# A change to a kernel

A Trainium2 kernel in raw Bass. Each change is traced through the code before it is run; then its result is given, and at the end why.

## The inputs

The reference program's inputs, by name, type and shape:

~~~text
x: float32 [16, 112, 256]
ctx_1024: float32 [16, 375, 256]
fside_BxSxS2_0: float32 [16, 112, 375]
mask_BxSxS2_ik1: int32 [16, 112, 375]
g_xattn: float32 [1]
g_ffn: float32 [1]
L0_xattn_wq_k: float32 [256, 256]
L0_xattn_wq_b: float32 [256]
L0_xattn_wk_k: float32 [256, 256]
L0_xattn_wk_b: float32 [256]
L0_xattn_wv_k: float32 [256, 256]
L0_xattn_wv_b: float32 [256]
L0_xattn_wo_k: float32 [256, 256]
L0_xattn_wo_b: float32 [256]
L0_ffn_norm_weight: float32 [256]
L0_ffn_router_w: float32 [8, 256]
L0_ffn_sw1: float32 [256, 1024]
L0_ffn_sb1: float32 [1024]
L0_ffn_sw2: float32 [1024, 256]
L0_ffn_sb2: float32 [256]
L0_ffn_ew1: float32 [8, 256, 1024]
L0_ffn_eb1: float32 [8, 1024]
L0_ffn_ew2: float32 [8, 1024, 256]
L0_ffn_eb2: float32 [8, 256]
~~~

## The kernel

This version passes the check below. Parts that the changes do not touch are left out, as marked.

~~~python
from contextlib import ExitStack
import concourse.bass as bass
from concourse import mybir
F32, F16, I32 = mybir.dt.float32, mybir.dt.float16, mybir.dt.int32
ALU = mybir.AluOpType
ACT = mybir.ActivationFunctionType
AX = mybir.AxisListType
P = 128
B, S, D = 16, 112, 256
S2, H = 375, 16
DH = D // H
T = B * S
NT = T // P
NTP = 8
KC = 3
KP = S2 // KC
ND = D // P
E, F = 8, 1024
NF = F // P
W2_CUTS = 4
TILE = 256
ST = T // TILE
RT = (2 * T + E * (TILE - 1)) // TILE
ZEROS = B - 4
ZT = -(-(RT + 2) // ZEROS)
ROWS = ZT * ZEROS * TILE
assert ROWS >= (RT + 2) * TILE
RW = 2 * D + 4
YPAD = 4
YROWS = YPAD + 2 * T
SMALLS = 10
PROBS = 8
BIAS_TILES = 2
LEAD = 4
QB = 4
QC = B // QB
Q_TILES = [range(-(-c * QB * S // P), -(-(c + 1) * QB * S // P)) for c in range(QC)]
FIRST, OTHERS = slice(0, Q_TILES[0].stop), slice(Q_TILES[0].stop, NT)
W_ORDER = (1, 0, 2, 3)
HI, LO = 0, 1
PASSES = ((HI, HI), (HI, LO), (LO, HI))
QUAD = 4
ORDER = [h + d for h in range(0, H, 2 * QUAD) for d in (0, 2, 4, 6, 1, 3, 5, 7)]
SLOT = 64
STACK = 3 * DH
PAIR = SLOT + STACK
AT = 2 * QUAD
S2P = KC * P
BACK = 2
LN_EPS, RMS_EPS = 1e-5, 1e-8
BIG = 3.0e38
DOUBLES = NT // 2
PJ_FROM = 11
def flamingo_block(nc, x, ctx, gp, mask, g_xattn, g_ffn, wq, bq, wk, bk, wv, bv, wo, bo, nw, router,
                   sw1, sb1, sw2, sb2, ew1, eb1, ew2, eb2, out):
    x_rows = x.rearrange("b s d -> (b s) d")
    out_rows = out.rearrange("b s d -> (b s) d")
    k_scratch = nc.dram_tensor("k_scratch", (B, H, STACK, S2), F16, kind="Internal").ap()
    q_scratch = nc.dram_tensor("q_scratch", (H, STACK, T), F16, kind="Internal").ap()
    x_sent = nc.dram_tensor("x_sent", (ROWS, RW), F16, kind="Internal").ap()
    y_back = nc.dram_tensor("y_back", (YROWS, D), F32, kind="Internal").ap()
    with ExitStack() as st:
        def sb(name, shape, dt):
            return st.enter_context(nc.sbuf_tensor(name, shape, dt))
        def sem(name):
            return st.enter_context(nc.semaphore(name))
        x_sb = sb("x_sb", [P, NT, D], F32)
        xnT = sb("xnT", [P, 2, ND, T], F16)
        oT = xnT
        x2T = xnT
        qT_all = sb("qT", [P, max(2 * ND * T, NT * RW)], F16)
        qT = qT_all[:, 0:2 * ND * T].rearrange("p (a b t) -> p a b t", a=2, b=ND)
        xpair = qT_all[:, 0:NT * RW].rearrange("p (i c) -> p i c", i=NT)
        xwords = qT_all[:, 0:NT * RW].bitcast(F32).rearrange("p (i c) -> p i c", i=NT)[:, :, D:D + 2]
        arena = sb("arena", [P, H // 2 * T // 2], F32)
        QW = 2 * H * P // 2
        qb_words = arena[:, 0:QW]
        qb = qb_words.bitcast(F16).rearrange("p (a j e t) -> p a j e t", a=2, j=H // 2, e=2)
        probsT = arena[0:KP, QW:QW + AT * KC * S].rearrange("p (n c q) -> p n c q", n=AT, c=KC)
        hid32 = arena[:, 0:NF * TILE].rearrange("p (f n) -> p f n", f=NF)
        hid = arena[:, NF * TILE:2 * NF * TILE].bitcast(F16).rearrange("p (a f n) -> p a f n", a=2, f=NF)
        back = arena[:, 0:NT * 2 * D].rearrange("p (i c d) -> p i c d", i=NT, c=2)
        ARENA, XN2 = H // 2 * T // 2, H // 2 * T // 2 - 9 * D
        assert XN2 >= QW + AT * KC * S and (NT - 9) * D <= QW
        xn2 = [arena[:, at:at + D] for at in ((XN2 + i * D) % ARENA for i in range(NT))]
        kst_all = sb("kst", [P, H * S2], F16)
        kst = kst_all[:, :].rearrange("p (a j k) -> p a j k", a=2, j=H // 2)
        kT = sb("kT", [P, 2, ND, S2], F16)
        ctx_in = sb("ctx_in", [KP, 2, KC, D], F32)
        ctx_pair = sb("ctx_pair", [KP, 2, KC, D], F16)
        ctxT = sb("ctxT", [P, 2, ND, S2P], F16)
        mask_in = sb("mask_in", [S, 2, S2], I32)
        neg = sb("neg", [S, 2, S2], F32)
# ... lines 94 to 97 left out
        XT = 2 * ND * TILE
        xT = probs_all[:, :].bitcast(F16)[:, 0:2 * XT]
        negmax = sb("negmax", [S, 2, H], F32)
        rowsum = sb("rowsum", [S, 2, H], F32)
        rinv = sb("rinv", [S, H], F32)
        rrow = sb("rrow", [S, H, DH], F32)
        rT = sb("rT", [P, ND, S], F32)
        o32 = sb("o32", [P, ND, S], F32)
        wpair = sb("wpair", [P, 4, 2, ND, D], F16)
        bcol_in = sb("bcol_in", [4, P], F32)
        bcol = sb("bcol", [P, 4], F32)
        BV_ROWS = (0, 32)
        bv_in = sb("bv_in", [BV_ROWS[1] + 1, D], F32)
        bv_high = sb("bv_high", [BV_ROWS[1] + 1, D], F16)
        bv_rows = sb("bv_rows", [P, D], F16)
        bv_ones = sb("bv_ones", [P, P], F16)
        bo_bc = sb("bo_bc", [P, D], F32)
        nw_bc = sb("nw_bc", [P, D], F32)
        b1 = sb("b1", [P, NF, E + 1], F32)
        sb2_bc = sb("sb2_bc", [P, D], F32)
        b2_bc = kst_all[:, :].bitcast(F32)[:, 0:E * D].rearrange("p (e d) -> p e d", e=E)
        r_in = sb("r_in", [E, D], F32)
        routerT = sb("routerT", [P, 2, ND, E], F16)
        gates = sb("gates", [P, 2], F32)
        ident = sb("ident", [P, P], F32)
        ident16 = sb("ident16", [P, P], F16)
        tri = sb("tri", [P, P], F16)
        ones16 = sb("ones16", [P, P], F16)
        stats = sb("stats", [P, NT, 6], F32)
        mv = sb("mv", [P, NT, 2], F32)
        nrm = sb("nrm", [P, 8, NT], F32)
        rt = sb("rt", [P, 6, NT, E], F32)
        order = sb("order", [P, E], F32)
        before = sb("before", [P, 2, NTP + NT, E], F32)
        top = sb("top", [P, 10, NT], F32)
        count16 = sb("count16", [P, 3, NT, E], F16)
        est = sb("est", [P, 6, E + E], F32)
        est_i = sb("est_i", [P, 2, E], I32)
        tile_of = sb("tile_of", [P, E + 2], I32)
        token_row = sb("token_row", [P, NT], I32)
        words_in = sb("words_in", [P, TILE // P, RW - 2 * D], F16)
        words = words_in[:, :, :].bitcast(F32)
        dest = sb("dest", [P, TILE // P], I32)
        slots = sb("slots", [P, 2, NT], I32)
        w1s = sb("w1s", [P, ND, F], F32)
        w2s = sb("w2s", [P, NF, D], F32)
        wstage = w2s[:, :, :].rearrange("p (n c) d -> p n c d", n=4)
        b1_in = w1s[0:E + 1, 0]
        w1 = sb("w1", [P, 2, 2, ND, F], F16)
        w2 = sb("w2", [P, 2, 2, NF, D], F16)
        PAD = 2 * DH
        values_pad = [w[0:KP, 1].rearrange("p a n c -> p (a n c)").bitcast(F32)[:, 0:KC * (H + 1) * PAD].rearrange(
            "p (c n) -> p c n", c=KC) for w in (w1, w2)]
        xn = w1[:, 0].rearrange("p a c f -> p (a c f)").bitcast(F32).rearrange("p (i d) -> p i d", d=D)
        NX = 2 * ND * F // 2 // D
        y_sb = sb("y_sb", [P, TILE // P, D], F32)
        zero = y_sb[:, :, :].rearrange("p a d -> p (a d)").bitcast(F16)
        ps = st.enter_context(nc.psum_tensor("ps", [P, 8, 512], F32))
        SC, PT, OB, PR = (0, 1), (2, 3), (4, 5), (6, 7)
        PJ = (4, 6, 7)
        in_x, in_w = [sem(f"in_x{n}") for n in range(QC)], [sem(f"in_wa{n}") for n in range(4)]
        in_small, in_bias = sem("in_small"), sem("in_bias")
        in_ctx = [sem(f"in_ctx{p}") for p in range(2)]
        in_mask = [sem(f"in_mask{p}") for p in range(2)]
        in_gp = [sem(f"in_gp{p}") for p in range(2)]
        consts = sem("consts")
        dve_step, act_step = sem("dve_step"), sem("act_step")
        dve_ask, act_ask, act_gave = sem("dve_ask"), sem("act_ask"), sem("act_gave")
        w_hi, w_lo = sem("w_hi"), sem("w_lo")
        small_T, small_out = sem("small_T"), sem("small_out")
        xn_made, xn_T, xn_hi, xn_lo = sem("xn_made"), sem("xn_T"), sem("xn_hi"), sem("xn_lo")
        q_mm, q_hi, q_lo = sem("q_mm"), sem("q_hi"), sem("q_lo")
        q_out = [sem(f"q_out{c}") for c in range(QC)]
        q_in = [sem(f"q_in{p}") for p in range(2)]
        bo_made, resid = sem("bo_made"), sem("resid")
        neg_made, bias_rows, ctx_pad = sem("neg_made"), sem("bias_rows"), sem("ctx_pad")
        ctx_hi, ctx_lo = sem("ctx_hi"), sem("ctx_lo")
        prep_mm, prep_act, prep_lo = sem("prep_mm"), sem("prep_act"), sem("prep_lo")
# ... lines 176 to 195 left out
        w1_hi, w1_lo, w2_hi, w2_lo = sem("w1_hi"), sem("w1_lo"), sem("w2_hi"), sem("w2_lo")
        xT_in, words_sent = sem("xT_in"), sem("words_sent")
        h_mm, h_relu, h_hi, h_split = sem("h_mm"), sem("h_relu"), sem("h_hi"), sem("h_split")
        y_mm, y_made, y_out = sem("y_mm"), sem("y_made"), sem("y_out")
# ... lines 200 to 203 left out
        SC_FREE, PROBS_FREE, PT_FREE, AT_FREE, O_FREE, Y_FREE = 2, PROBS, 2, 2, 2, 16 * TILE // P
        def bank(n, rows, cols):
            return ps[0:rows, n, 0:cols]
        POOL_HEADS = (2, 6, 8, 12)
        NPOOL, NDVE = len(POOL_HEADS), H - len(POOL_HEADS)
        def by_pool(n):
            return sum(m <= n for m in POOL_HEADS)
        def by_dve(n):
            return n + 1 - by_pool(n)
        CTX0, CTX1, GP, KEYS0, KEYS1, VALUES2, VALUES01 = range(7)
        def prep_bank(p, use):
            return PR[(p + use) % 2]
        def turned_ctx(k, at):
            return ps[:, at, 0:KC * P].bitcast(F16).rearrange("p (a c n) -> p a c n", a=2, c=KC)
        def turned_sums(at):
            return ps[:, at, 256:256 + ND * S].rearrange("p (c q) -> p c q", c=ND)
        @block.sync
        def _(sp):
            w_of = (wq, wk, wv, wo)
            def load_x(n):
                tiles = slice(Q_TILES[n].start, Q_TILES[n].stop)
                rows = slice(tiles.start * P, tiles.stop * P)
                sp.dma_start(x_sb[:, tiles], x_rows[rows].rearrange("(i p) d -> p i d", p=P)).then_inc(in_x[n], 16)
            def load_attention_weights(n):
                sp.dma_start(wstage[:, n], w_of[n].rearrange("(c p) n -> p c n", p=P)).then_inc(in_w[n], 16)
            def load_context(b, p):
                sp.dma_start(ctx_in[:, p], ctx[bass.ds(b, 1)].rearrange("a (c p) d -> p (a c) d", p=KP)).then_inc(in_ctx[p], 16)
            def load_mask(b, p):
                sp.dma_start(mask_in[:, p], mask[bass.ds(b, 1)].rearrange("a q k -> q (a k)")).then_inc(in_mask[p], 16)
            def load_group_prob(b, p):
                sp.dma_start(gp_in[:, p], gp[bass.ds(b, 1)].rearrange("a q k -> q (a k)")).then_inc(in_gp[p], 16)
            load_x(0)
            load_attention_weights(W_ORDER[0])
# ... lines 237 to 260 left out
            def store_keys(b, m):
                high, low = sp.compute_val(7 * b + 1 + KEYS0 + m), sp.compute_val(2 * b + 1 + m)
                rows = k_scratch[bass.ds(b, 1), m * H // ND:(m + 1) * H // ND].rearrange("a h (d n) k -> (a h d) n k", n=3)
                sp.wait_ge(in_x[0], 16)
                sp.wait_ge(prep_act, high)
                sp.dma_start(rows[:, 0:2], kT[:, HI, m].unsqueeze(1).to_broadcast([P, 2, S2])).then_inc(k_out[m], 16)
                sp.wait_ge(in_x[0], 16)
                sp.wait_ge(prep_lo, low)
                sp.dma_start(rows[:, 2], kT[:, LO, m]).then_inc(k_out[m], 16)
            def stack_keys(b, p, m):
                stored = sp.compute_val(32 * b + 32)
                sp.wait_ge(in_x[0], 16)
                sp.wait_ge(k_out[m], stored)
                heads = k_scratch[bass.ds(b, 1), m * H // ND:(m + 1) * H // ND].rearrange("a h r k -> (a h) r k")
                for par in range(2):
                    lo, pairs = par * SLOT, slice(m * H // 2 // ND, (m + 1) * H // 2 // ND)
                    sp.dma_start(kst[lo:lo + STACK, p, pairs], heads.rearrange("(j e) r k -> e r j k", e=2)[par]
                                 ).then_inc(k_in[p][m], 16)
            def load_up(e):
                if e > 0:
                    sp.wait_ge(w1_lo, e + 1)
                sp.dma_start(w1s[:, :, :], ew1[e].rearrange("(c p) f -> p c f", p=P)).then_inc(in_w1, 16)
            def load_down(e):
                if e > 0:
                    sp.wait_ge(w2_lo, 1 + W2_CUTS * e)
                sp.dma_start(w2s[:, :, :], ew2[e].rearrange("(c p) d -> p c d", p=P)).then_inc(in_w2, 16)
            def store_queries(c):
                cols = slice(c * QB * S, (c + 1) * QB * S)
                for m in range(ND):
                    rows = q_scratch[m * H // ND:(m + 1) * H // ND, :, cols].rearrange("h (d n) t -> (h d) n t", n=3)
                    sp.wait_ge(q_hi, ND * c + m + 1)
                    sp.dma_start(rows[:, 0:3:2], qT[:, HI, m, cols].unsqueeze(1).to_broadcast([P, 2, QB * S])).then_inc(q_out[c], 16)
                    sp.wait_ge(q_lo, ND * c + m + 1)
                    sp.dma_start(rows[:, 1], qT[:, LO, m, cols]).then_inc(q_out[c], 16)
            def load_queries(b, p):
                for par in range(2):
                    sp.dma_start(qb[par * SLOT:par * SLOT + STACK, p, :, par, 0:S],
                                 q_scratch[:, :, bass.ds(b * S, S)].rearrange("(j e) r t -> e r j t", e=2)[par]).then_inc(q_in[p], 16)
            store_queries(0)
            for m in range(ND):
# ... lines 301 to 307 left out
            def send_zeros(t):
                sp.dma_start(x_sent[bass.ds(t * ZT * TILE, ZT * TILE)].rearrange("(a p) c -> p a c", p=P),
                             zero[:, 0:RW].unsqueeze(1).to_broadcast([P, ZT * TILE // P, RW])).then_inc(z_done, 16)
            def next_context(t, p):
                next_t = sp.compute_val(t + 1)
                sp.wait_ge(in_x[0], 16)
                sp.wait_ge(ctx_lo, next_t)
                load_context(t + 2, p)
            def next_mask(t, p):
                next_t = sp.compute_val(t + 1)
                sp.wait_ge(in_x[0], 16)
                sp.wait_ge(neg_made, next_t)
                load_mask(t + 2, p)
# ... lines 321 to 340 left out
                if isinstance(t, int) and t + 1 < QC:
                    store_queries(t + 1)
                if isinstance(t, int) and t + 1 == QC:
                    sp.wait_ge(small_T, 2)
                    sp.dma_start(w1s[:, :, :], sw1.rearrange("(c p) f -> p c f", p=P)).then_inc(in_w1, 16)
                if isinstance(t, int) and t == QC:
                    sp.wait_ge(w_lo, 4)
                    sp.dma_start(w2s[:, :, :], sw2.rearrange("(c p) d -> p c d", p=P)).then_inc(in_w2, 16)
                if more and not (isinstance(t, int) and t < 2):
                    send_zeros(t - 2)
            next_context(0, 0)
            next_mask(0, 0)
            for t in range(QC + 1):
                step(t, t % 2)
            for c in range(2, QC):
                sp.wait_ge(q_out[c], 64)
            with sp.Fori(QC // 2, B // 2 - 2) as i:
                step(2 * i + 1, 1)
                step(2 * i + 2, 0)
            send_zeros(B - 5)
            step(B - 3, 1, False)
            step(B - 2, 0, False)
            sp.wait_ge(w1_lo, 1)
            sp.wait_ge(w2_lo, 1)
            load_up(0)
            load_down(0)
            sp.wait_ge(av_made, H // QUAD * B + AT_FREE)
            sp.dma_start(b2_bc, eb2.partition_broadcast(P)).then_inc(in_b2, 16)
            load_up(1)
            load_down(1)
            def load_turned(r):
                to = sp.compute_val((r & 1) * XT)
                sp.dma_start_transpose(xT[:, bass.ds(to, XT)].rearrange("p (k n) -> p k n", n=TILE),
                                       x_sent[bass.ds(r * TILE, TILE), 0:2 * D]).then_inc(xT_in, 16)
            def load_words(r):
                sp.dma_start(words_in[:, :, :], x_sent[bass.ds(r * TILE, TILE), 2 * D:RW].rearrange("(a p) c -> p a c", p=P)).then_inc(words_sent, 16)
            sp.wait_ge(scattered, 16 * 2 * NT)
            load_turned(0)
            load_words(0)
            sp.wait_ge(xT_in, 16)
            load_turned(1)
            sp.wait_ge(tiles_made, 1)
            end = sp.value_load(tile_of[0:1, 0:1], min_val=0, max_val=RT)
            for e in range(E):
                first = end
                if e + 2 < E:
                    load_up(e + 2)
                    load_down(e + 2)
                end = sp.value_load(tile_of[0:1, e + 1:e + 2], min_val=e + 1, max_val=RT)
                with sp.Fori(first, end) as r:
                    used, landed, named = sp.compute_val(NF * r + NF * (ST + 1)), sp.compute_val(16 * r + 32), sp.compute_val(2 * r + 1)
                    sp.wait_ge(in_x[0], 16)
                    sp.wait_ge(h_mm, used)
                    sp.wait_ge(in_x[0], 16)
                    sp.wait_ge(xT_in, landed)
                    load_turned(r + 2)
                    sp.wait_ge(in_x[0], 16)
                    sp.wait_ge(dest_cmp, named)
                    load_words(r + 1)
            turned, sent = sp.compute_val(end * 16 + 32), sp.compute_val(end * 16 + 16)
            sp.wait_ge(in_x[0], 16)
            sp.wait_ge(xT_in, turned)
            sp.wait_ge(in_x[0], 16)
            sp.wait_ge(words_sent, sent)
            done = sp.compute_val(end * Y_FREE + Y_FREE)
            sp.wait_ge(in_x[0], 16)
            sp.wait_ge(y_out, done)
            for n in range(NT // BACK):
                sp.dma_start(back[:, n * BACK:(n + 1) * BACK].rearrange("p i c d -> p i (c d)"),
                             y_back[YPAD + n * BACK * 2 * P:YPAD + (n + 1) * BACK * 2 * P].rearrange("(i p c) d -> p i (c d)", p=P, c=2)
                             ).then_inc(back_in[n], 16)
            for n in range(NT // BACK):
                sp.wait_ge(mixed, (n + 1) * BACK)
                rows, tiles = slice(n * BACK * P, (n + 1) * BACK * P), slice(n * BACK, (n + 1) * BACK)
                sp.dma_start(out_rows[rows].rearrange("(i p) d -> p i d", p=P), x_sb[:, tiles]).then_inc(out_done, 16)
            sp.wait_ge(out_done, 16 * NT // BACK)
        @block.gpsimd
        def _(pool):
            pool.memset(ident[:, :], 0.0).then_inc(consts, 1)
            pool.wait_ge(consts, 1)
            pool.affine_select(out=ident[:, :], in_=ident[:, :], compare_op=ALU.not_equal, fill=1.0,
                               base=0, pattern=[[-1, P]], channel_multiplier=1).then_inc(consts, 1)
            pool.wait_ge(consts, 2)
            pool.tensor_copy(ident16[:, :], ident[:, :]).then_inc(consts, 1)
            pool.memset(ones16[:, :], 1.0).then_inc(consts, 1)
            pool.wait_ge(consts, 4)
            for w in (w1, w2):
                pool.memset(w[:, 1].rearrange("p a n c -> p (a n c)").bitcast(F32), 0.0).then_inc(pad_zero, 1)
            pool.wait_ge(pad_zero, 2)
            pool.memset(kst_all[32:64].bitcast(F32), 0.0).then_inc(gap_zero, 1)
            pool.wait_ge(gap_zero, 1)
            pool.memset(qb_words, 0.0).then_inc(gap_zero, 1)
            pool.memset(ctxT[:, :, :, S2:S2P], 0.0).then_inc(ctx_pad, 1)
            pool.memset(bv_rows[:, :], 0.0).then_inc(bias_rows, 1)
            pool.memset(bv_ones[:, :], 0.0).then_inc(bias_rows, 1)
            pool.wait_ge(bias_rows, 2)
            for n, row in enumerate(BV_ROWS):
                pool.memset(bv_ones[row:row + 1], 1.0).then_inc(bias_rows, 1)
                pool.wait_ge(bias_rows, n + 3)
            def make_neg(b, p, n):
                loaded = pool.compute_val(16 * n)
                pool.wait_ge(consts, 4)
                pool.wait_ge(in_mask[p], loaded)
                pool.tensor_scalar(neg[:, p], mask_in[:, p], 1.0e9, -1.0e9, ALU.mult, ALU.add).then_inc(neg_made, 1)
            def context_high(b, p, n, turned, chunks):
                loaded = pool.compute_val(16 * n)
                pool.wait_ge(consts, 4)
                pool.wait_ge(in_ctx[p], loaded)
                if turned is not None:
                    pool.wait_ge(prep_mm, turned)
                pool.tensor_copy(ctx_pair[:, HI, chunks], ctx_in[:, p, chunks]).then_inc(ctx_hi, chunks.stop - chunks.start)
            def context_low(b, p):
                now = pool.compute_val(KC * b + KC)
                pool.wait_ge(consts, 4)
                pool.wait_ge(ctx_hi, now)
                pool.tensor_tensor(ctx_pair[:, LO], ctx_in[:, p], ctx_pair[:, HI], ALU.subtract).then_inc(ctx_lo, 1)
            context_high(0, 0, 1, None, slice(0, KC))
            context_low(0, 0)
            make_neg(0, 0, 1)
            context_high(1, 1, 1, 2 + CTX1, slice(0, KC))
            context_low(1, 1)
            pool.memset(zero, 0.0).then_inc(sent_zero, 1)
            pool.wait_ge(sent_zero, 1)
            for a in range(TILE // P):
                pool.dma_start(y_back[2 * a:2 * a + 2], y_sb[0:2, 0]).then_inc(y_out, 16)
            pool.memset(tri[:, :], 0.0).then_inc(consts, 1)
            pool.wait_ge(consts, 5)
            pool.affine_select(out=tri[:, :], in_=tri[:, :], compare_op=ALU.is_ge, fill=1.0,
                               base=0, pattern=[[-1, P]], channel_multiplier=1).then_inc(consts, 1)
# ... lines 470 to 475 left out
            def times_group_prob(t, n, p, loaded=None):
                now = pool.compute_val(H * t + n + 1)
                pool.wait_ge(consts, 4)
                if loaded is not None:
                    loaded = pool.compute_val(16 * loaded)
                    pool.wait_ge(in_gp[p], loaded)
                pool.wait_ge(exp_made, now)
                pool.tensor_tensor(probs[:, n % PROBS], probs[:, n % PROBS], gp_in[:, p], ALU.mult).then_inc(gp_times, 1)
            def spread_inverse(t):
                now = pool.compute_val(t + 1)
                pool.wait_ge(consts, 4)
                pool.wait_ge(ri_made, now)
                if not (isinstance(t, int) and t == 0):
                    turned = pool.compute_val(t)
                    pool.wait_ge(rT_mm, turned)
                pool.tensor_copy(rrow[:, :, :], rinv[:, :].unsqueeze(2).to_broadcast([S, H, DH])).then_inc(rr_made, 1)
            def split_out(t):
                read, now = pool.compute_val(t + 1 + O_FREE), pool.compute_val(t + 1)
                cols = bass.ds(t * S, S)
                pool.wait_ge(consts, 4)
                pool.wait_ge(o_read, read)
                pool.tensor_copy(oT[:, HI, :, cols], o32[:, :, :]).then_inc(oT_hi, 1)
                pool.wait_ge(consts, 4)
                pool.wait_ge(oT_hi, now)
                pool.tensor_tensor(oT[:, LO, :, cols], o32[:, :, :], oT[:, HI, :, cols], ALU.subtract).then_inc(oT_lo, 1)
            SPLIT_FROM, W_CUTS = B - 5, 4
# ... lines 502 to 523 left out
            def add_out_bias(n):
                if n == 0:
                    pool.wait_ge(bo_made, 1)
                    pool.wait_ge(xn_made, NT)
                if n * BIAS_TILES < NT:
                    tiles = slice(n * BIAS_TILES, min((n + 1) * BIAS_TILES, NT))
                    pool.tensor_tensor(x_sb[:, tiles], x_sb[:, tiles],
                                       bo_bc[:, :].unsqueeze(1).to_broadcast([P, tiles.stop - tiles.start, D]), ALU.add).then_inc(resid, 1)
# ... lines 532 to 561 left out
            def split_down(n, p):
                pool.wait_ge(in_w2, 16 * n + 16)
                for k in range(W2_CUTS):
                    cut = slice(k * NF // W2_CUTS, (k + 1) * NF // W2_CUTS)
                    pool.tensor_copy(w2[:, p, HI, cut], w2s[:, cut]).then_inc(w2_hi, 1)
                    pool.wait_ge(w2_hi, 2 + W2_CUTS * (n - 1) + k)
                    pool.tensor_tensor(w2[:, p, LO, cut], w2s[:, cut], w2[:, p, HI, cut], ALU.subtract).then_inc(w2_lo, 1)
# ... lines 569 to 582 left out
            for i in range(NT):
                for j in range(2):
                    pool.indirect_dma_start(x_sent[:, :], bass.IndirectOffsetOnAxis(ap=slots[:, j, i:i + 1], axis=0),
                                            xpair[:, i], None).then_inc(scattered, 16)
            pool.wait_ge(h_split, NF // 2 * (ST - 2))
            split_down(1, 1)
            pool.wait_ge(tiles_made, 1)
            for e in range(E):
# ... lines 591 to 597 left out
                with pool.Fori(first, end) as r:
                    made = pool.compute_val(2 * r + 2 * ST + 4)
                    pool.wait_ge(consts, 4)
                    pool.wait_ge(y_made, made)
                    for a in range(TILE // P):
                        pool.indirect_dma_start(y_back[:, :], bass.IndirectOffsetOnAxis(ap=dest[:, a:a + 1], axis=0),
                                                y_sb[:, a], None).then_inc(y_out, 16)
        @block.scalar
        def _(act):
            def weights_high(n):
                act.wait_ge(in_w[n], 16)
                act.activation(wpair[:, n, HI], wstage[:, n], ACT.Copy, scale=0.25 if n == 0 else 1.0).then_inc(w_hi, 1)
            def turned_high(tiles):
                for i in tiles:
                    act.wait_ge(xn_T, i + 1)
                    act.activation(xnT[:, HI, :, i * P:(i + 1) * P], bank(i % 4, P, D).rearrange("p (c t) -> p c t", c=ND),
                                   ACT.Copy).then_inc(xn_hi, 1)
            def queries_high(c):
                for m in range(ND):
                    act.wait_ge(q_mm, ND * c + m + 1)
                    act.activation(qT[:, HI, m, c * QB * S:(c + 1) * QB * S], bank(OB[m], P, QB * S), ACT.Identity,
                                   bias=bcol[:, m:m + 1]).then_inc(q_hi, 1)
# ... lines 620 to 645 left out
            def head_columns(p, first, end):
                return values_pad[p][:, first:end, 0:H * PAD].rearrange("p c (h e) -> p c h e", h=H)[:, :, :, DH:PAD]
            def take_sums(t, at):
                act.wait_ge(rT_mm, t + 1)
                act.wait_ge(o_read, t + O_FREE)
                act.activation(rT[:, :, :], turned_sums(at), ACT.Copy).then_inc(rT_made, 1)
# ... lines 652 to 686 left out
            def copy_probs(t, n):
                act.wait_ge(pt_made, 16 * t + n + 1 + PROBS_FREE)
                act.wait_ge(av_made, H // QUAD * t + n // QUAD - 1 + AT_FREE)
                act.activation(probsT[:, n % AT], bank(PT[n % 2], KP, KC * S).rearrange("p (c q) -> p c q", c=KC), ACT.Copy).then_inc(pt_copied, 1)
            PIECES = {4: KEYS0, 6: KEYS1, 10: VALUES2, 14: VALUES01}
# ... lines 692 to 716 left out
            def center(tiles):
                for i in tiles:
                    act.wait_ge(x2_mean, i + 1)
                    act.activation(xn2[i], x_sb[:, i], ACT.Identity, bias=mv[:, i, 0:1], scale=-1.0).then_inc(n2_centered, 1)
            def normal_high(i):
                act.wait_ge(n2_made, i + 1)
                act.activation(xpair[:, i, 0:D], xn2[i], ACT.Copy, scale=nrm[:, 2, i:i + 1]).then_inc(n2_hi[0], 1)
            def turned(j):
                act.wait_ge(n2_T, 2 * j + 2)
                act.activation(x2T[:, :, :, 2 * j * P:2 * (j + 1) * P].rearrange("p a c t -> p (a c) t"),
                               ps[:, j % 4].bitcast(F16).rearrange("p (c t) -> p c t", t=2 * P), ACT.Copy).then_inc(n2_Ts, 1)
            act.activation(nrm[:, 5, FIRST], nrm[:, 2, FIRST], ACT.Sqrt)
            center(range(2 * (H - PJ_FROM) - 4))
# ... lines 730 to 740 left out
            def split_high(n, p):
                act.wait_ge(in_w1, 16 * n + 16)
                act.activation(w1[:, p, HI], w1s[:, :, :], ACT.Copy).then_inc(w1_hi, 1)
            def activate(i, e):
                for f in range(NF):
                    act.wait_ge(h_mm, NF * i + (f | 1) + 1)
                    act.activation(hid32[:, f], ps[:, f // 2 % 4, f % 2 * TILE:(f % 2 + 1) * TILE], ACT.Relu,
                                   bias=b1[:, f, e:e + 1]).then_inc(h_relu, 1)
                    if f % 2 == 1:
                        two = slice(f - 1, f + 1)
                        act.wait_ge(h_relu, NF * i + f + 1)
                        act.activation(hid[:, HI, two], hid32[:, two], ACT.Copy).then_inc(h_hi, 1)
# ... lines 753 to 769 left out
        def _(pe):
# ... lines 771 to 773 left out
            def turn_x(tiles):
                for i in tiles:
                    pe.wait_ge(xn_made, i + 1)
                    if i >= 4:
                        pe.wait_ge(xn_lo, i - 3)
                    for c in range(ND):
                        mm = pe.transpose(ps[:, i % 4, c * P:(c + 1) * P], xn[:, i % NX, c * P:(c + 1) * P], ident[:, :])
                    mm.then_inc(xn_T, 1)
            def queries(c):
                pe.wait_ge(w_lo, 2)
                pe.wait_ge(xn_hi, Q_TILES[c].stop)
                pe.wait_ge(xn_lo, Q_TILES[c].stop)
                for m in range(ND):
                    if c > 0:
                        pe.wait_ge(q_lo, ND * (c - 1) + m + 1)
                    parts = [(w, a, k) for k in range(ND) for w, a in PASSES]
                    for j, (w, a, k) in enumerate(parts):
                        mm = pe.matmul(bank(OB[m], P, QB * S), wpair[:, 0, w, k, m * P:(m + 1) * P],
                                       xnT[:, a, k, c * QB * S:(c + 1) * QB * S], start=(j == 0), stop=(j == len(parts) - 1))
                    mm.then_inc(q_mm, 1)
# ... lines 794 to 804 left out
                for a in range(2):
                    mm = pe.transpose(turned_ctx(k, at)[:, a, third, 0:KP], ctx_pair[:, a, third, k * P:(k + 1) * P], ident16[0:KP, 0:KP])
                if third == KC - 1:
                    mm.then_inc(prep_mm, 1)
            def keys(b, m, part, p, third):
                if third == 0:
                    if m == 0 and part == 0:
                        pe.wait_ge(prep_act, 7 * b + 1 + CTX1)
                    elif m == 1 and part == 0:
                        pe.wait_ge(prep_act, 7 * b + 1 + GP)
                    if part == 0 and isinstance(b, int) and b == 0 and m == 0:
                        pe.wait_ge(w_lo, 1)
                        pe.wait_ge(prep_act, 2 + CTX1)
                w, a = PASSES[third]
                mm = pe.matmul(bank(prep_bank(p, KEYS0 + m), P, S2), wpair[:, 1, w, part, m * P:(m + 1) * P], ctxT[:, a, part, 0:S2],
                               start=(part == 0 and third == 0), stop=(part == 1 and third == 2))
                if part == 1 and third == 2:
                    mm.then_inc(prep_mm, 1)
            def turn_gp(t, p, n, third):
                if third == 0:
                    pe.wait_ge(in_gp[p], 16 * n)
                    if isinstance(t, int) and t == B - 1:
                        pe.wait_ge(prep_act, 7 * t + 1 + VALUES01)
                    else:
                        pe.wait_ge(prep_act, 7 * t + 8 + CTX0)
                mm = pe.transpose(ps[0:KP, prep_bank(1 - p, GP), third * S:(third + 1) * S], gp_in[:, p, third * KP:(third + 1) * KP],
                                  ident[0:S, 0:S])
                if third == KC - 1:
                    mm.then_inc(prep_mm, 1)
            def vals(b, c, part, p, third):
                if part == 0 and third == 0:
                    if c == 2:
                        pe.wait_ge(prep_lo, 2 * b + 1)
                        if isinstance(b, int) and b == 0:
                            pe.wait_ge(w_lo, 5)
                            pe.wait_ge(ctx_pad, 1)
                    elif c == 0:
                        pe.wait_ge(prep_lo, 2 * b + 2)
                to = ps[:, prep_bank(p, VALUES2 if c == 2 else VALUES01), c % 2 * D:c % 2 * D + D]
                if part == 0 and third == 0:
                    pe.matmul(to, bv_ones[:, :], bv_rows[:, :], start=True, stop=False)
                a, w = PASSES[third]
                mm = pe.matmul(to, ctxT[:, a, part, c * KP:c * KP + P], wpair[:, 2, w, part], start=False, stop=(part == 1 and third == 2))
                if part == 1 and third == 2 and c > 0:
                    mm.then_inc(prep_mm, 1)
            def context_whole(b, k, p):
                for third in range(KC):
                    turn_ctx(b, k, p, third)
            def keys_whole(b, p):
                for m in range(ND):
                    for part in range(2):
                        for third in range(KC):
                            keys(b, m, part, p, third)
            def values_whole(b, p):
                for c in (2, 0, 1):
                    for part in range(2):
                        for third in range(KC):
                            vals(b, c, part, p, third)
            def group_prob_whole(t, p, n):
                for third in range(KC):
                    turn_gp(t, p, n, third)
            def turn_sums(t, at):
                pe.wait_ge(rr_made, t + 1 + O_FREE)
                for c in range(ND):
                    mm = pe.transpose(turned_sums(at)[:, c], rrow[:, c * H // ND:(c + 1) * H // ND].rearrange("q h d -> q (h d)"),
                                      ident[0:S, 0:S])
                mm.then_inc(rT_mm, 1)
            def scores(t, n, p, loaded=None):
                h = ORDER[n]
                if n % (H // ND) == 0:
                    pe.wait_ge(k_in[p][n // (H // ND)], loaded)
                if n == 0:
                    pe.wait_ge(q_in[p], loaded)
                pe.wait_ge(sc_read, 16 * t + n + 1)
                pe.matmul(bank(SC[n % 2], P, S2), qb[0:PAIR, p, h // 2, h % 2], kst[0:PAIR, p, h // 2], start=True, stop=True).then_inc(sc_made, 1)
# ... lines 880 to 1004 left out
            def route(i):
                pe.wait_ge(n2_Ts, i // 2 + 1)
                parts = [(a, w, k) for k in range(ND) for a in range(2) for w in range(2)]
                for j, (a, w, k) in enumerate(parts):
                    mm = pe.matmul(ps[:, PR[1], P + i * E:P + (i + 1) * E], x2T[:, a, k, i * P:(i + 1) * P], routerT[:, w, k],
                                   start=(j == 0), stop=(j == len(parts) - 1))
                mm.then_inc(rl_mm, 1)
            def turn_normal(i):
                pe.wait_ge(n2_hi[i % 2], i // 2 + 1)
                pe.wait_ge(n2_lo, i + 1)
                if i >= 8 and i % 2 == 0:
                    pe.wait_ge(n2_Ts, i // 2 - 3)
                to = ps[:, i // 2 % 4].bitcast(F16).rearrange("p (c t) -> p c t", t=2 * P)
                for c in range(2 * ND):
                    mm = pe.transpose(to[:, c, i % 2 * P:(i % 2 + 1) * P], xpair[:, i, c * P:(c + 1) * P], ident16[:, :])
                mm.then_inc(n2_T, 1)
            def hidden(p, rows, columns=range(NF)):
                for f in columns:
                    parts = [(w, a, k) for k in range(ND) for w, a in PASSES]
                    for j, (w, a, k) in enumerate(parts):
                        mm = pe.matmul(ps[:, f // 2 % 4, f % 2 * TILE:(f % 2 + 1) * TILE], w1[:, p, w, k, f * P:(f + 1) * P],
                                       rows(a, k), start=(j == 0), stop=(j == len(parts) - 1))
                    mm.then_inc(h_mm, 1)
            def shared_rows(i):
                return lambda a, k: x2T[:, a, k, bass.ds(i * TILE, TILE)]
            for i in range(NT):
                turn_normal(i)
# ... lines 1032 to 1039 left out
            def results(i, p):
                halves = range(TILE // P)
                for f in range(NF):
                    if f % 2 == 0:
# ... lines 1044 to 1052 left out
            def shared_tile(i):
                hidden(0, shared_rows(i))
                results(i, 0)
            def rank_pairs():
                pe.wait_ge(consts, 6)
                pe.wait_ge(cnt_made, 1)
                rk = bank(PR[1], P, NT * E)
                pe.matmul(rk, tri[:, :], count16[:, 0].rearrange("p i e -> p (i e)"), start=True, stop=False)
                pe.matmul(rk, ones16[:, :], count16[:, 1].rearrange("p i e -> p (i e)"), start=False, stop=True).then_inc(rank_mm, 1)
                pe.matmul(ps[:, PR[1], NT * E:(NT + 1) * E], ones16[:, :], count16[:, 2, 0], start=True, stop=True).then_inc(rank_mm, 1)
# ... lines 1063 to 1071 left out
            for e in range(E):
# ... lines 1073 to 1076 left out
                with pe.Fori(first, end) as r:
                    at = [pe.compute_val((r & 1) * XT + j * TILE) for j in range(2 * ND)]
                    turned = pe.compute_val(16 * r + 16)
                    pe.wait_ge(consts, 3)
                    pe.wait_ge(xT_in, turned)
                    hidden(p, lambda a, k: xT[:, bass.ds(at[a * ND + k], TILE)])
                    pe.wait_ge(w2_lo, 1 + W2_CUTS * (e + 1))
                    results(r + ST, p)
        @block.vector
        def _(dve):
            steps = [0]
            def then(ins):
                steps[0] += 1
                ins.then_inc(dve_step, 1)
                dve.wait_ge(dve_step, steps[0])
            def inverse_root(gave, some):
                dve.wait_ge(act_gave, gave)
                then(dve.reciprocal(nrm[:, 3, some], nrm[:, 1, some]))
                then(dve.tensor_tensor(nrm[:, 3, some], nrm[:, 3, some], nrm[:, 0, some], ALU.mult))
                then(dve.tensor_tensor(nrm[:, 3, some], nrm[:, 3, some], nrm[:, 1, some], ALU.add))
                then(dve.tensor_scalar(nrm[:, 3, some], nrm[:, 3, some], 0.5, None, ALU.mult))
                then(dve.reciprocal(nrm[:, 2, some], nrm[:, 3, some]))
            def take_stats(tiles):
                for i in tiles:
                    last = dve.bn_stats(stats[:, i], x_sb[:, i])
                then(last)
                for i in tiles:
                    last = dve.bn_aggr(mv[:, i], stats[:, i])
                then(last)
# ... lines 1106 to 1108 left out
            def weights_low(n):
                dve.wait_ge(w_hi, W_ORDER.index(n) + 1)
                if n == 0:
                    dve.scalar_tensor_tensor(wpair[:, 0, LO], wstage[:, 0], 0.25, wpair[:, 0, HI], ALU.mult, ALU.subtract).then_inc(w_lo, 1)
                else:
                    dve.tensor_tensor(wpair[:, n, LO], wstage[:, n], wpair[:, n, HI], ALU.subtract).then_inc(w_lo, 1)
            def norm_x(tiles):
                for i in tiles:
                    if i >= NX:
                        dve.wait_ge(xn_T, i - NX + 1)
                    dve.tensor_scalar(xn[:, i % NX], x_sb[:, i], mv[:, i, 0:1], nrm[:, 2, i:i + 1], ALU.subtract, ALU.mult).then_inc(xn_made, 1)
            def turned_low(tiles):
                for i in tiles:
                    dve.wait_ge(xn_hi, i + 1)
                    cols = slice(i * P, (i + 1) * P)
                    dve.tensor_tensor(xnT[:, LO, :, cols], bank(i % 4, P, D).rearrange("p (c t) -> p c t", c=ND),
                                      xnT[:, HI, :, cols], ALU.subtract).then_inc(xn_lo, 1)
            def queries_low(c):
                for m in range(ND):
                    dve.wait_ge(q_hi, ND * c + m + 1)
                    cols = slice(c * QB * S, (c + 1) * QB * S)
                    dve.scalar_tensor_tensor(qT[:, LO, m, cols], bank(OB[m], P, QB * S), bcol[:, m:m + 1], qT[:, HI, m, cols],
                                             ALU.add, ALU.subtract).then_inc(q_lo, 1)
            def keys_low(b, m, p):
                dve.wait_ge(prep_act, 7 * b + 1 + KEYS0 + m)
                dve.scalar_tensor_tensor(kT[:, LO, m], bank(prep_bank(p, KEYS0 + m), P, S2), bcol[:, 2 + m:3 + m], kT[:, HI, m],
                                         ALU.add, ALU.subtract).then_inc(prep_lo, 1)
# ... lines 1136 to 1169 left out
            def mask_scores(t, n, p):
                if n == 0:
                    dve.wait_ge(neg_made, t + 1)
                head = dve.compute_val(16 * t + n + 1)
                dve.wait_ge(neg_made, 1)
                dve.wait_ge(sc_made, head)
                dve.wait_ge(pt_made, head)
                dve.tensor_tensor_reduce(probs[:, n % PROBS], bank(SC[n % 2], S, S2), neg[:, p], -1.0, BIG, ALU.add, ALU.min,
                                         negmax[:, p, n:n + 1]).then_inc(sc_read, 1)
            def weigh(t, n, p):
                dve.wait_ge(pt_made, 16 * t + n + 1 + PROBS_FREE)
                dve.wait_ge(av_made, H // QUAD * t + n // QUAD - 1 + AT_FREE)
                if n == 0:
                    if isinstance(t, int) and t == B - 1:
                        dve.wait_ge(prep_act, 7 * B + 1)
                    else:
                        dve.wait_ge(prep_act, 7 * t + 8 + GP)
                dve.tensor_tensor(probsT[:, n % AT], bank(PT[n % 2], KP, KC * S).rearrange("p (c q) -> p c q", c=KC),
                                  gpT[:, p], ALU.mult).then_inc(pt_read, 1)
            def invert_sums(t, p):
                dve.wait_ge(exp_made, 16 * t + 16)
                if not (isinstance(t, int) and t == 0):
                    dve.wait_ge(rr_made, t + O_FREE)
                dve.reciprocal(rinv[:, :], rowsum[:, p]).then_inc(ri_made, 1)
            def divide(t, p):
                dve.wait_ge(av_made, H // QUAD * (t + 1) + AT_FREE)
                dve.wait_ge(rT_made, t + 1)
                if not (isinstance(t, int) and t == 0):
                    dve.wait_ge(oT_lo, t)
                dve.tensor_tensor(o32[:, :, :], bank(OB[p], P, ND * S).rearrange("p (c q) -> p c q", c=ND), rT[:, :, :],
                                  ALU.mult).then_inc(o_read, 1)
            for n in range(LEAD):
                mask_scores(0, n, 0)
            def tile_stats(i):
                dve.wait_ge(x2_made, i + 1)
                dve.bn_stats(stats[:, i], x_sb[:, i]).then_inc(x2_stats, 1)
            def tile_mean(i):
                dve.wait_ge(x2_stats, i + 1)
                dve.bn_aggr(mv[:, i], stats[:, i]).then_inc(x2_mean, 1)
            def take_projection(i):
                dve.wait_ge(pj_mm, i + 1)
                if i == 0:
                    dve.wait_ge(resid, -(-NT // BIAS_TILES))
                dve.scalar_tensor_tensor(x_sb[:, i], bank(PJ[i % 3], P, D), gates[:, 0:1], x_sb[:, i], ALU.mult, ALU.add).then_inc(x2_made, 1)
                if i >= 1:
                    tile_stats(i - 1)
                if i >= 2:
                    tile_mean(i - 2)
# ... lines 1218 to 1242 left out
            def negative_root():
                dve.wait_ge(x2_mean, NT)
                then(dve.tensor_scalar(nrm[:, 4], mv[:, :, 1], LN_EPS, 0.25 * RMS_EPS, ALU.add, ALU.mult))
                dve.scalar_tensor_tensor(nrm[:, 0], mv[:, :, 1], 0.25, nrm[:, 4], ALU.mult, ALU.add).then_inc(dve_ask, 1)
                dve.wait_ge(act_gave, 4)
                then(dve.reciprocal(nrm[:, 3], nrm[:, 1]))
                then(dve.tensor_tensor(nrm[:, 3], nrm[:, 3], nrm[:, 0], ALU.mult))
                then(dve.scalar_tensor_tensor(nrm[:, 3], nrm[:, 3], -1.0, nrm[:, 1], ALU.mult, ALU.subtract))
                dve.reciprocal(nrm[:, 2], nrm[:, 3]).then_inc(root_made, 1)
# ... lines 1252 to 1257 left out
            def normal_high(i):
                dve.wait_ge(n2_made, i + 1)
                dve.tensor_scalar(xpair[:, i, 0:D], xn2[i], nrm[:, 2, i:i + 1], None, ALU.mult).then_inc(n2_hi[1], 1)
            def normal_low(i):
                dve.wait_ge(n2_hi[i % 2], i // 2 + 1)
                dve.scalar_tensor_tensor(xpair[:, i, D:2 * D], xn2[i], nrm[:, 2, i:i + 1], xpair[:, i, 0:D],
                                         ALU.mult, ALU.subtract).then_inc(n2_lo, 1)
# ... lines 1265 to 1270 left out
            def spread(col):
                return col.unsqueeze(2).to_broadcast([P, NT, E])
            def choose(src, n):
                then(dve.tensor_reduce(top[:, n], src, AX.X, ALU.max))
                then(dve.tensor_tensor(rt[:, 3], src, spread(top[:, n]), ALU.is_equal))
                then(dve.tensor_tensor(rt[:, 3], rt[:, 3], order[:, :].unsqueeze(1).to_broadcast([P, NT, E]), ALU.mult))
                then(dve.tensor_reduce(top[:, 2 + n], rt[:, 3], AX.X, ALU.max))
                then(dve.tensor_tensor(rt[:, n], rt[:, 3], spread(top[:, 2 + n]), ALU.is_equal))
            def running(buf, n, pad, steps):
                for k in range(steps):
                    src, to = buf(k % 2), buf((k + 1) % 2)
                    then(dve.tensor_tensor(to[:, pad:pad + n], src[:, pad:pad + n], src[:, pad - 2 ** k:pad - 2 ** k + n], ALU.add))
            def choose_experts():
                dve.wait_ge(rl_mm, NT)
                dve.wait_ge(sum_zero, E + 3)
                choose(logit, 0)
                then(dve.scalar_tensor_tensor(rt[:, 2], rt[:, 0], -BIG, logit, ALU.mult, ALU.add))
                choose(rt[:, 2], 1)
                then(dve.tensor_tensor(before[:, 0, NTP:NTP + NT], rt[:, 0], rt[:, 1], ALU.add))
                then(dve.tensor_copy(count16[:, 0], before[:, 0, NTP:NTP + NT]))
                running(lambda k: before[:, k], NT, NTP, 4)
                then(dve.tensor_copy(count16[:, 1], before[:, 0, NTP - 1:NTP - 1 + NT]))
                dve.tensor_copy(count16[:, 2, 0], before[:, 0, NTP + NT - 1]).then_inc(cnt_made, 1)
                dve.tensor_copy(xwords[:, :, 1], top[:, 2]).then_inc(word_made, 1)
            def place_pairs():
                dve.wait_ge(rank_mm, 2)
                then(dve.tensor_scalar(est_i[:, 0, :], ps[:, PR[1], NT * E:(NT + 1) * E], 1.0, float(TILE - 1), ALU.max, ALU.add))
                then(dve.tensor_scalar(est_i[:, 1, :], est_i[:, 0, :], TILE.bit_length() - 1, None, ALU.arith_shift_right))
                then(dve.tensor_copy(est[:, 0, E:2 * E], est_i[:, 1, :]))
                running(lambda k: est[:, k], E, E, 3)
                dve.tensor_copy(tile_of[:, 0:E + 1], est[:, 1, E - 1:2 * E]).then_inc(tiles_made, 1)
                then(dve.tensor_scalar(est[:, 4, 0:E], est[:, 1, E - 1:2 * E - 1], float(TILE), None, ALU.mult))
                then(dve.tensor_tensor(rt[:, 4], bank(PR[1], P, NT * E).rearrange("p (i e) -> p i e", e=E),
                                       est[:, 4, 0:E].unsqueeze(1).to_broadcast([P, NT, E]), ALU.add))
# ... lines 1305 to 1309 left out
            def split_hidden(i):
                for g in range(NF // 2):
                    two = slice(2 * g, 2 * g + 2)
                    dve.wait_ge(h_hi, (NF // 2) * i + g + 1)
                    dve.tensor_tensor(hid[:, LO, two], hid32[:, two], hid[:, HI, two], ALU.subtract).then_inc(h_split, 1)
            def split_up_low(n, p):
                dve.wait_ge(w1_hi, n + 1)
                dve.tensor_tensor(w1[:, p, LO], w1s[:, :, :], w1[:, p, HI], ALU.subtract).then_inc(w1_lo, 1)
            def add_shared(i):
                two = bass.ds(2 * i, 2)
                dve.tensor_tensor(x_sb[:, two], x_sb[:, two], sb2_bc[:, :].unsqueeze(1).to_broadcast([P, 2, D]), ALU.add).then_inc(sb2_added, 1)
                dve.wait_ge(sb2_added, i + 1)
                for a in range(TILE // P):
                    dve.wait_ge(y_mm, 2 * i + a + 1)
                    row = bass.ds(2 * i + a, 1)
                    dve.scalar_tensor_tensor(x_sb[:, row].rearrange("p a d -> p (a d)"), ps[:, 4 + a, 0:D], gates[:, 1:2],
                                             x_sb[:, row].rearrange("p a d -> p (a d)"), ALU.mult, ALU.add).then_inc(y_made, 1)
            def weigh_pairs():
                dve.wait_ge(act_gave, 5)
                then(dve.tensor_scalar(top[:, 6:8], top[:, 6:8], 1.0, None, ALU.add))
                then(dve.reciprocal(top[:, 6:8], top[:, 6:8]))
                then(dve.tensor_tensor(top[:, 8], top[:, 6], top[:, 7], ALU.add))
                then(dve.tensor_scalar(top[:, 8], top[:, 8], 1e-6, None, ALU.add))
                then(dve.reciprocal(top[:, 9], top[:, 8]))
                then(dve.tensor_scalar(top[:, 9], top[:, 9], gates[:, 1:2], None, ALU.mult))
                then(dve.tensor_tensor(top[:, 6:8], top[:, 6:8], top[:, 9].unsqueeze(1).to_broadcast([P, 2, NT]), ALU.mult))
# ... lines 1336 to 1353 left out
            for e in range(E):
# ... lines 1355 to 1358 left out
                with dve.Fori(first, end) as r:
                    split_hidden(r + ST)
                    dve.wait_ge(words_sent, 16 * r + 16)
                    dve.wait_ge(y_out, r * Y_FREE + Y_FREE)
                    dve.scalar_tensor_tensor(dest[:, :], words[:, :, 1], float(E - e), words[:, :, 0], ALU.not_equal, ALU.add).then_inc(dest_cmp, 1)
                    dve.wait_ge(dest_cmp, 2 * r + 1)
                    dve.tensor_scalar(dest[:, 1:2], dest[:, 1:2], 2.0, None, ALU.max).then_inc(dest_cmp, 1)
                    for a in range(TILE // P):
                        dve.wait_ge(y_mm, 2 * r + 2 * ST + a + 1)
                        dve.tensor_tensor(y_sb[:, a], ps[:, 4 + a, 0:D], b2_bc[:, e], ALU.add).then_inc(y_made, 1)
# ... lines 1369 to 1373 left out
_INS = ['x', 'ctx_1024', 'fside_BxSxS2_0', 'mask_BxSxS2_ik1', 'g_xattn', 'g_ffn', 'L0_xattn_wq_k', 'L0_xattn_wq_b',
# ... lines 1375 to 1377 left out
_OUTS = [((B, S, D), 'float32')]
def kernel(**inputs):
# ... lines 1380 to 1385 left out
    for name in _INS:
        a = _np.ascontiguousarray(inputs[name])
        arrays[f"in_{name}_dram"] = a
        args.append(nc.dram_tensor(f"in_{name}_dram", a.shape, _mybir.dt.from_np(a.dtype), kind="ExternalInput").ap())
    for i, (shape, dtype) in enumerate(_OUTS):
        dt = _mybir.dt.from_np(_np.dtype(dtype))
        args.append(nc.dram_tensor(f"out_{i}_dram", shape, dt, kind="ExternalOutput").ap())
# ... lines 1393 to 1397 left out
~~~

## The check

Each version is built for the chip and then run in the instruction-level simulator with its race detector on. The run must end, and the outputs must be finite and agree with the reference within bounds. A version can fail by a data race, a semaphore race, a deadlock, NaN or inf, wrong values, a read of memory that it has not written, or a refusal by the build. The simulator fills memory that was never written with NaN and refuses most reads of bytes that still belong to an earlier tile.

## Change 1, to the kernel above

~~~diff
--- before.py
+++ after.py
@@ -25,7 +25,9 @@
 ZT = -(-(RT + 2) // ZEROS)
 ROWS = ZT * ZEROS * TILE
 assert ROWS >= (RT + 2) * TILE
-RW = 2 * D + 4
+WORDS = 4
+LINE = 32
+RW = -(-(2 * D + WORDS) // LINE) * LINE
 YPAD = 4
 YROWS = YPAD + 2 * T
 SMALLS = 10
@@ -135,7 +137,7 @@
         est_i = sb("est_i", [P, 2, E], I32)
         tile_of = sb("tile_of", [P, E + 2], I32)
         token_row = sb("token_row", [P, NT], I32)
-        words_in = sb("words_in", [P, TILE // P, RW - 2 * D], F16)
+        words_in = sb("words_in", [P, TILE // P, WORDS], F16)
         words = words_in[:, :, :].bitcast(F32)
         dest = sb("dest", [P, TILE // P], I32)
         slots = sb("slots", [P, 2, NT], I32)
@@ -373,7 +375,7 @@
                 sp.dma_start_transpose(xT[:, bass.ds(to, XT)].rearrange("p (k n) -> p k n", n=TILE),
                                        x_sent[bass.ds(r * TILE, TILE), 0:2 * D]).then_inc(xT_in, 16)
             def load_words(r):
-                sp.dma_start(words_in[:, :, :], x_sent[bass.ds(r * TILE, TILE), 2 * D:RW].rearrange("(a p) c -> p a c", p=P)).then_inc(words_sent, 16)
+                sp.dma_start(words_in[:, :, :], x_sent[bass.ds(r * TILE, TILE), 2 * D:2 * D + WORDS].rearrange("(a p) c -> p a c", p=P)).then_inc(words_sent, 16)
             sp.wait_ge(scattered, 16 * 2 * NT)
             load_turned(0)
             load_words(0)
~~~

### Trace

1. Hunks in order.
   - Hunk 1 replaces `RW = 2 * D + 4` with `WORDS = 4`, `LINE = 32` and a rounded `RW`. It reaches the shapes of `x_sent`, `qT_all`, `xpair` and `xwords`, and the width of `send_zeros`.
   - Hunk 2 sets the last dimension of `words_in` to `WORDS`.
   - Hunk 3 makes `load_words` read columns `2 * D:2 * D + WORDS`.
   - No semaphore, PSUM bank or loop changes.

2. Numbers. D = 256, so 2D + 4 = 516 becomes ceil(516/32)·32 = 544. A row goes from 1032 to 1088 bytes. T = 1792 and NT = 14. `max(2 * ND * T, NT * RW)` was max(7168, 7224) = 7224 and is now max(7168, 7616) = 7616 fp16 per partition. Growth is 784 bytes per partition, which is small, and part of the allocation list (lines 94 to 97) is left out, so no total is formed.

3. Do the float views still name the right columns? `xwords` bitcasts to 14 rows of 272 words and takes `D:D + 2` = 256:258, which are fp16 columns 512:516. `load_words` reads 512:516 of `x_sent`. `words_in` is [128, 2, 4] fp16, the same shape as before, and its bitcast gives 2 words. `words[:, :, 0]` and `words[:, :, 1]` therefore keep their meaning, and both sides of the DMA have shape [128, 2, 4].

4. Does the transposing load change? Its source is `x_sent[bass.ds(r * TILE, TILE), 0:2 * D]`: 256 rows by 512 fp16, with the pitch now 1088 bytes. The destination `xT` is unchanged. The Trainium skill asks for a 2-byte dtype, partitions in multiples of 16 and 32-byte SBUF alignment; none is broken by the pitch.

5. Is `send_zeros` still inside its source? `zero` is `y_sb` seen as fp16: 2·256·2 = 1024 columns. `zero[:, 0:RW]` takes 544, and all 1024 were set by `pool.memset(zero, 0.0)`. The destination is [128, ZT·2, 544], with the same row count. ROWS depends on neither `RW` nor `LINE`. This closes.

6. Who writes the padding, columns 516:544 of each `xpair` row? The printed writers are `xpair[:, i, 0:D]` (both `normal_high` functions), `xpair[:, i, D:2 * D]` (`normal_low`) and `xwords[:, :, 1]`. The view `xwords` can hold only columns 512:516. So nothing writes 516:544 under that name. Before the change columns 0:516 were the entire row.

7. Is the padding read? The scatter is `pool.indirect_dma_start(x_sent[:, :], ..., xpair[:, i], None)`, with `xpair[:, i]` spanning all 544 columns. Yes, twice for each of the 14 tiles.

8. Do older bytes lie beneath the padding? `xpair` aliases `qT_all`, whose first 7168 columns are `qT`; `queries_high` and `queries_low` fill that for both a, both m and all T columns.
   - i = 0: padding at 516:544, holding finite query data.
   - i = 6: row at 3264, padding at 3780:3808, finite.
   - i = 12: row 6528:7072, padding 7044:7072, below 7168, finite.
   - i = 13: row 7072:7616, padding 7588:7616, wholly above 7168.

   So 28 fp16, 56 bytes on each of 128 partitions, lie outside `qT` and outside every printed write. The old layout's last row was 6708:7224, covered fully by the normalised pair plus its words.

9. Could an initial fill cover the tail? The printed Pool memsets are `ident`, `ones16`, `w1` and `w2` halves, `kst_all[32:64]`, `qb_words`, the `ctxT` pad, `bv_rows`, `bv_ones`, `zero` and `tri`. None names `qT_all`. The left-out lines may hold other writes, but the diff adds none, and the old allocation ended at 7224, below these bytes.

10. Are the stale query bytes under rows 0 to 12 ordered before the scatter? `queries_low` waits on `q_hi` and runs on VectorE before the later routing work there, which the scatter follows through `slots`; part of that chain (`place_pairs`) is left out. No printed line opens a race.

11. Does the garbage reach a result? `load_turned` stops at column 512 and `load_words` at 516, so the 28 columns in `x_sent` are never consumed. Output values would be right. The harm is the read itself: at i = 13 the scatter's source includes never-written SBUF, which the check lists as a failure.

12. Forecast: alignment, views and zero rows hold. The one fault met is the scatter of `xpair[:, 13]`, reading columns 7588:7616 of `qT_all` that no printed line writes, on every schedule. The doubt is whether a DMA that only carries NaN padding to unread DRAM is refused, or is reported as NaN instead. An unwritten read is the expected failure.

Verdict before the run: it reads memory that it has not written, or goes out of bounds (chance of passing: 23 in 100).

### Result

The version read memory that it had not written, or went out of bounds.

~~~text
RuntimeError: Attempt to read data for sbuf tensor qT (id: 8) accessed memory that's partially uninitialized
~~~

## Trying a fix

Steps 8 and 12 found this: tensor `qT` in the message is `qT_all`, and its partially uninitialized bytes are columns 7588:7616, the padding of `xpair[:, 13]`, scattered whole. Only that last padding needs an ordered initial write; the wider pitch can stay.

~~~diff
--- before.py
+++ after.py
@@ -464,4 +464,6 @@
             pool.memset(zero, 0.0).then_inc(sent_zero, 1)
             pool.wait_ge(sent_zero, 1)
+            pool.memset(xpair[:, NT - 1, 2 * D + WORDS:RW], 0.0).then_inc(sent_zero, 1)
+            pool.wait_ge(sent_zero, 2)
             for a in range(TILE // P):
                 pool.dma_start(y_back[2 * a:2 * a + 2], y_sb[0:2, 0]).then_inc(y_out, 16)
~~~

The memset fills exactly columns 7588:7616, which neither the queries nor the normalised pairs touch, and Pool waits for it before any scatter. Its increment follows the first `sent_zero` increment through the existing wait, so a left-out wait for 1 stays sound. A left-out use of a higher `sent_zero` count, or a fault behind this one such as the transposing load at the new pitch, remains a small risk. Chance of passing: 88 in 100.

The patched version passed the check.

The run confirms that writing columns 7588:7616 ends the refused read; the patched version was not run on a chip. The patch cures the unwritten read and keeps the wider pitch. It changes no output value, since no printed load takes these columns of `x_sent`; what it restores is the check's rule on written memory. The forecast's remark about left-out waits on `sent_zero` was a guess; the run met no fault from it. No other printed place needs mending.

## Why change 1 failed

The deciding rule is the check's: no read of memory that the version has not written, whether or not the bytes are used later. Before the change, 14·516 = 7224 ended the buffer, and the writers covered every column of each row, so the same whole-row scatter was covered. The writer of the first word, `xwords[:, :, 0]`, is not printed; that the kernel passed before the change bears this out.

By the printed code only the checker objects, as the trace's step 11 shows.

The trace in hindsight. The forecast was right. Step 8 decided it, with steps 6 and 7 supplying the missing writer and the full-width read; these hold. Steps 6 and 9 rested on printed writers, with lines left out between them; the refusal, and the pass once those columns were filled, bear them out. Step 10 left part of its order to `place_pairs`, which is partly left out; the patched version passed with no race reported there. Step 12's doubt is settled: the read itself was refused, not reported later as NaN.

To carry over. When a row is padded wider in a buffer that a DMA sends whole, check who writes the padding of every row, above all the last one, which may lie beyond the aliased tensor that happened to fill the others.
